# A change to a kernel

A Trainium2 kernel in Tile for eight cores. Each change is traced through the code before it is run; then its result is given, and at the end why.

## The inputs

From the reference program:

~~~python
kernel_name = 'mk_audio_tower_d1_tok_audfeat512_r4_ec619f'
~~~

The reference program's inputs, by name, type and shape, before any split over the cores:

~~~text
x: bfloat16 [32, 125, 64]
L0_tok_kernel: bfloat16 [9, 64, 128]
L0_tok_bias: bfloat16 [128]
L0_attn_Wk: bfloat16 [128, 128]
L0_attn_bk: bfloat16 [128]
L0_attn_Wv: bfloat16 [128, 128]
L0_attn_bv: bfloat16 [128]
L0_attn_Wq: bfloat16 [128, 128]
L0_attn_bq: bfloat16 [128]
L0_attn_Wo: bfloat16 [128, 128]
L0_attn_bo: bfloat16 [128]
L0_ffn_gate_w: bfloat16 [8, 128]
L0_ffn_base_w1: bfloat16 [8, 256, 128]
L0_ffn_spline_w1: bfloat16 [8, 256, 128, 8]
L0_ffn_scaler_w1: bfloat16 [8, 256, 128]
L0_ffn_base_w2: bfloat16 [8, 256, 128]
L0_ffn_spline_w2: bfloat16 [8, 256, 128, 8]
L0_ffn_scaler_w2: bfloat16 [8, 256, 128]
L0_ffn_base_w3: bfloat16 [8, 128, 256]
L0_ffn_spline_w3: bfloat16 [8, 128, 256, 8]
L0_ffn_scaler_w3: bfloat16 [8, 128, 256]
~~~

## The kernel

This version passes the check below.

~~~python
import contextlib
import numpy as np
import concourse.bass as bass
import concourse.tile as tile
from concourse import mybir
from concourse.kernels.custom_comms.mesh import tile_mesh_allgather_device
AF = mybir.ActivationFunctionType
OP = mybir.AluOpType
BF = mybir.dt.bfloat16
FH = mybir.dt.float16
F32 = mybir.dt.float32
I32 = mybir.dt.int32
U32 = mybir.dt.uint32
SH = ("core_a", "core_b", "hbm")
ALL = [list(range(8))]
T = 117
NB = 4
NT = T * NB
E = 8
P = 128
NKA, NKB, NKC = 16, 16, 8
GR = ((0, 64), (64, 96), (96, 112), (112, 120), (120, 128))
def input_shard_spec():
    spec = {"x": (SH, None, None)}
    for w in ("1", "2", "3"):
        spec["L0_ffn_base_w" + w] = (SH, None, None)
        spec["L0_ffn_scaler_w" + w] = (SH, None, None)
        spec["L0_ffn_spline_w" + w] = (SH, None, None, None)
    return spec
def kernel(tc, ins, outs):
    nc = tc.nc
    out = outs[0]
    ctx = contextlib.ExitStack()
    with ctx:
        cst = ctx.enter_context(tc.sbuf_pool(name="cst", bufs=1))
        mw = ctx.enter_context(tc.sbuf_pool(name="mw", bufs=1))
        wstk = contextlib.ExitStack()
        ctx_c = contextlib.ExitStack()
        raw = wstk.enter_context(tc.sbuf_pool(name="raw", bufs=1))
        dp = ctx.enter_context(tc.tile_pool(name="dp", bufs=1, space=bass.MemoryType.DRAM))
        ps = ctx.enter_context(tc.psum_pool(name="ps", bufs=6))
        V = nc.vector
        A = nc.scalar
        G = nc.gpsimd
        PE = nc.tensor
        def psum(shape, dt=F32):
            return ps.tile(shape, dt, tag="ps", name="ps")
        ii = np.arange(T)
        dd = ii[None, :] - ii[:, None]
        mask_np = np.where(dd > 0, 0.1 * np.power(0.9, np.maximum(dd - 1, 0)), 0.0).astype(np.float32)
        cen_np = np.arange(10) - 4.5
        cols = [
            np.eye(P),
            np.pad(mask_np, ((0, P - T), (0, 0))),
            np.tile(np.arange(8)[None, :], (P, 1)),
            np.tile(cen_np[None, :], (P, 1)),
            np.tile(-cen_np[None, :], (P, 1)),
            np.zeros((P, 0)),
            np.zeros((P, 0)),
            np.tile(((7 - np.arange(8)) / 16.0)[None, :], (P, 1)),
            np.tile(np.repeat([lo + 1 for lo, _ in GR], E)[None, :], (P, 1)),
            np.tile(np.repeat([hi - lo for lo, hi in GR], E)[None, :], (P, 1)),
            np.tile(np.array([1e9, 1e9] + [hi - lo + 0.5 for lo, hi in GR] + [0.5])[None, :], (P, 1)),
        ]
        offs = np.cumsum([0] + [c.shape[1] for c in cols])
        ctab = nc.inline_tensor(np.ascontiguousarray(np.concatenate(cols, axis=1).astype(np.float32)))
        cp = cst.tile([P, int(offs[-1])], F32, name="cp")
        itab = nc.inline_tensor(np.concatenate([np.eye(P), np.tile(np.arange(1, 129)[None, :], (P, 1)),
                                                np.pad((dd > 0).astype(np.float32), ((0, P - T), (0, 0)))], axis=1).astype(mybir.dt.np(BF)))
        cb = cst.tile([P, 2 * P + T], BF, name="cb")
        A.dma_start(cb[:], itab[:, :])
        ident = cb[:, 0:P]
        iota1 = cb[:, P:2 * P]
        tri = cb[:T, 2 * P:]
        dw = np.arange(125)[:, None] - np.arange(T)[None, :]
        btab = nc.inline_tensor(((dw >= 0) & (dw < 9)).astype(np.float32))
        band = raw.tile([125, T], F32, name="band")
        def cc(i, p=P):
            return cp[:p, int(offs[i]):int(offs[i + 1])]
        identf = cc(0)
        dmask = cc(1, T)
        iota8 = cc(2)
        cen = cc(3)
        ncen = cc(4)
        ones = cst.tile([P, P], BF, name="ones")
        V.memset(ones[:], 1.0)
        warm = cst.tile([1, 1], F32, name="warm")
        A.activation(warm[:], ones[0:1, 0:1], AF.Silu)
        xd = [raw.tile([125, 2, 128], BF, name="xd%d" % i) for i in range(2)]
        for i in range(2):
            V.memset(xd[i][96:125, :, 64:128], 0.0)
            nc.sync.dma_start(xd[i][:, :, 0:64], ins["x"][2 * i:2 * i + 2].rearrange("b t c -> t b c"))
            A.dma_start(xd[i][0:124, :, 64:128], ins["x"][2 * i:2 * i + 2, 1:125, :].rearrange("b t c -> t b c"))
        kern = raw.tile([P, 4, 128], BF, name="kern")
        kern8 = raw.tile([64, 128], BF, name="kern8")
        kr = ins["L0_tok_kernel"]
        raw1 = raw.tile([P, 2, P, 8], BF, name="raw1")
        raw2 = raw.tile([P, 2, P, 8], BF, name="raw2")
        raw3 = raw.tile([P, 2, P, 8], BF, name="raw3")
        bs = [raw.tile([P, 2, P], BF, name="bs%d" % i) for i in range(3)]
        sc = [raw.tile([P, 2, P], BF, name="sc%d" % i) for i in range(3)]
        def small_w(eng, dst, nm, w, hf):
            src = ins["L0_ffn_%s_w%d" % (nm, w)][0]
            if w < 3:
                eng.dma_start(dst[:, hf], src[P * hf:P * hf + P])
            else:
                eng.dma_start(dst[:], src.rearrange("o (fh i) -> o fh i", i=P))
        S = nc.sync
        A.dma_start(kern8[:], kr[8])
        A.dma_start(band[:], btab[:, :])
        S.dma_start(kern[:], kr[0:8].rearrange("(j two) c f -> (two c) j f", two=2))
        for hf in range(2):
            sl = slice(P * hf, P * hf + P)
            small_w(S, sc[0], "scaler", 1, hf)
            S.dma_start(raw1[:, hf], ins["L0_ffn_spline_w1"][0, sl])
            small_w(S, sc[1], "scaler", 2, hf)
            S.dma_start(raw2[:, hf], ins["L0_ffn_spline_w2"][0, sl])
            small_w(S, bs[0], "base", 1, hf)
            small_w(S, bs[1], "base", 2, hf)
        S.dma_start(cp[:], ctab[:, :])
        small_w(S, sc[2], "scaler", 3, 0)
        small_w(S, bs[2], "base", 3, 0)
        S.dma_start(raw3[:], ins["L0_ffn_spline_w3"][0].rearrange("o (fh i) c -> o fh i c", i=P))
        tokb = raw.tile([T, 128], BF, name="tokb")
        bob = raw.tile([T, 128], BF, name="bob")
        wq_ = raw.tile([P, P], BF, name="wq_")
        wk_ = raw.tile([P, P], BF, name="wk_")
        wv_ = raw.tile([P, P], BF, name="wv_")
        wo_ = raw.tile([P, P], BF, name="wo_")
        bcol = raw.tile([P, 3], BF, name="bcol")
        gw = raw.tile([E, P], BF, name="gw")
        G.dma_start(tokb[:], ins["L0_tok_bias"][:].partition_broadcast(T))
        G.dma_start(bob[:], ins["L0_attn_bo"][:].partition_broadcast(T))
        G.dma_start(wk_[:], ins["L0_attn_Wk"][:, :])
        G.dma_start(wq_[:], ins["L0_attn_Wq"][:, :])
        G.dma_start(wv_[:], ins["L0_attn_Wv"][:, :])
        G.dma_start(wo_[:], ins["L0_attn_Wo"][:, :])
        for j, n in enumerate(("bk", "bq", "bv")):
            G.dma_start(bcol[:, j:j + 1], ins["L0_attn_" + n][:].unsqueeze(1))
        G.dma_start(gw[:], ins["L0_ffn_gate_w"][:, :])
        def small(n, shape, dt=F32):
            return cst.tile(shape, dt, name=n)
        HB = range(2)
        xT, pcs = [], []
        xsq = raw.tile([125, NB, 64], F32, name="xsq")
        xss = small("xss", [125, NB])
        for i in HB:
            sl = slice(2 * i, 2 * i + 2)
            V.tensor_tensor(xsq[:, sl], xd[i][:, :, 0:64], xd[i][:, :, 0:64], op=OP.mult)
            V.tensor_reduce(xss[:, sl], xsq[:, sl], axis=mybir.AxisListType.X, op=OP.add)
        for i in HB:
            pt = psum([P, 2, P], BF)
            for b in range(2):
                PE.transpose(pt[:, b, 0:125], xd[i][:, b], ident[:125, :125])
            xt_ = raw.tile([P, 2, 125], BF, name="xT%d" % i)
            V.tensor_copy(xt_[:], pt[:, :, 0:125])
            xT.append(xt_)
        wE = [cst.tile([P, E, 2, 9, P], BF, name="wE%d" % i) for i in range(2)]
        w3E = [cst.tile([P, E, 9, P], BF, name="w3E%d" % i) for i in range(2)]
        mW = [mw.tile([P, 2, 9, P], BF, name="mW%d" % i, tag="m%d" % i) for i in range(2)]
        mW3 = [mw.tile([P, 9, P], BF, name="mW3%d" % i, tag="n%d" % i) for i in range(2)]
        scT = [raw.tile([P, 2, P], BF, name="scT%d" % i) for i in range(3)]
        def prep_sc(w, js):
            n = len(js)
            pt = psum([P, 2, P], BF)
            for k, j in enumerate(js):
                PE.transpose(pt[:, k], sc[w][:, j], ident[:])
            A.copy(scT[w][:, js[0]:js[0] + n], pt[:, 0:n])
        def prep_bs(w, js):
            pt = psum([P, 2, P], BF)
            for k, j in enumerate(js):
                PE.transpose(pt[:, k], bs[w][:, j], ident[:])
            for k, j in enumerate(js):
                dst = mW[j][:, w, 8] if w < 2 else mW3[j][:, 8]
                A.copy(dst, pt[:, k])
        def prep_spline(w, j):
            src = (raw1, raw2, raw3)[w]
            pt = psum([P, 8, P], BF)
            for c in range(8):
                PE.transpose(pt[:, c], src[:, j, :, c], ident[:])
            dst = mW[j][:, w, 0:8] if w < 2 else mW3[j][:, 0:8]
            V.tensor_tensor(dst, pt[:], scT[w][:, j:j + 1].broadcast_to([P, 8, P]), op=OP.mult)
        cx = ctx_c.enter_context(tc.collective(replica_groups=ALL, shared_outs=[wE[0][:], wE[1][:], w3E[0][:], w3E[1][:]], sems=4))
        PAT = "R p w s o -> S p R w s o"
        pw = psum([T, NB])
        PE.matmul(pw[:], band[:], xss[:], start=True, stop=True)
        prep_sc(0, (0,))
        prep_spline(0, 0)
        prep_sc(1, (0,))
        prep_spline(1, 0)
        prep_bs(0, (0,))
        prep_bs(1, (0,))
        cx.remote_dma_broadcast_einops(wE[0][:], mW[0][:], remote_sem=cx.sems[0], repeat=PAT)
        for i in HB:
            pc = psum([T, 2, P])
            for b in range(2):
                for j in range(4):
                    PE.matmul(pc[:, b], xT[i][:, b, 2 * j:2 * j + T], kern[:, j], start=(j == 0), stop=False)
                PE.matmul(pc[:, b], xT[i][0:64, b, 8:8 + T], kern8[:], start=False, stop=True)
            pcs.append(pc)
        def rsqrt(y, x, tmp):
            V.tensor_scalar(y.bitcast(I32), x.bitcast(I32), -0.5, float(0x5f3759df), op0=OP.mult, op1=OP.add)
            for _ in range(2):
                V.tensor_tensor(tmp, y, y, op=OP.mult)
                V.scalar_tensor_tensor(tmp, tmp, -0.5, x, op0=OP.mult, op1=OP.mult)
                V.scalar_tensor_tensor(y, tmp, 1.5, y, op0=OP.add, op1=OP.mult)
        wr = small("wr", [T, NB])
        wsq = small("wsq", [T, NB])
        wt = small("wt", [T, NB])
        V.tensor_scalar(wsq[:], pw[:], 1e-30, None, op0=OP.max)
        rsqrt(wr[:], wsq[:], wt[:])
        V.scalar_tensor_tensor(wt[:], wr[:], -1e-7, wr[:], op0=OP.mult, op1=OP.mult)
        V.tensor_tensor(wr[:], wr[:], wt[:], op=OP.add)
        V.tensor_scalar(wr[:], wr[:], 1.0, 1.0 / (1.0 + 1e-7), op0=OP.min, op1=OP.mult)
        h, hbo, th1 = [], [], []
        for i in HB:
            t_ = raw.tile([T, 2, P], F32, name="th1_%d" % i)
            for b in range(2):
                A.activation(t_[:, b], pcs[i][:, b], AF.Tanh, scale=wr[:, 2 * i + b:2 * i + b + 1])
            th1.append(t_)
        for i in HB:
            h_ = raw.tile([T, 2, P], F32, name="h%d" % i)
            V.tensor_tensor(h_[:], th1[i][:], tokb[:].unsqueeze(1).broadcast_to([T, 2, P]), op=OP.add)
            V.tensor_scalar(h_[:], h_[:], 0.0, None, op0=OP.max)
            h.append(h_)
        def layernorm(dsts, srcs, n):
            mvs, rss = [], []
            for i in HB:
                st = small("st%s%d" % (n, i), [T, 2, 6])
                mv = small("mv%s%d" % (n, i), [T, 2, 2])
                rs = small("rs%s%d" % (n, i), [T, 2])
                for b in range(2):
                    V.bn_stats(st[:, b], srcs[i][:, b])
                for b in range(2):
                    V.bn_aggr(mv[:, b], st[:, b])
                ve = small("ve%s%d" % (n, i), [T, 2])
                tm = small("tm%s%d" % (n, i), [T, 2])
                V.tensor_scalar(ve[:], mv[:, :, 1], 1e-5, None, op0=OP.add)
                rsqrt(rs[:], ve[:], tm[:])
                mvs.append(mv)
                rss.append(rs)
            for i in HB:
                for b in range(2):
                    V.tensor_scalar(dsts[i][:, b], srcs[i][:, b], mvs[i][:, b, 0:1], rss[i][:, b:b + 1],
                                    op0=OP.subtract, op1=OP.mult)
        xn = [raw.tile([T, 2, P], BF, name="xn%d" % i) for i in HB]
        layernorm(xn, h, "1")
        for i in HB:
            hb_ = raw.tile([T, 2, P], F32, name="hbo%d" % i)
            G.tensor_tensor(hb_[:], h[i][:], bob[:].unsqueeze(1).broadcast_to([T, 2, P]), op=OP.add)
            hbo.append(hb_)
        prep_sc(0, (1,))
        prep_spline(0, 1)
        prep_sc(1, (1,))
        prep_spline(1, 1)
        prep_bs(0, (1,))
        prep_bs(1, (1,))
        cx.remote_dma_broadcast_einops(wE[1][:], mW[1][:], remote_sem=cx.sems[1], repeat=PAT)
        prep_sc(2, (0, 1))
        prep_bs(2, (0, 1))
        for j in range(2):
            prep_spline(2, j)
            cx.remote_dma_broadcast_einops(w3E[j][:], mW3[j][:], remote_sem=cx.sems[2 + j], repeat="R p s o -> S p R s o")
        for i, dst in enumerate((wE[0], wE[1], w3E[0], w3E[1])):
            cx.wait_inc(cx.sems[i], 16, acquire=[dst[:]])
        ctx_c.close()
        wvT = raw.tile([P, P], BF, name="wvT")
        wvo = raw.tile([P, P], BF, name="wvo")
        bvo = raw.tile([1, P], BF, name="bvo")
        gwT = raw.tile([P, E], F32, name="gwT")
        pt = psum([P, P], BF)
        PE.transpose(pt[:], wv_[:], ident[:])
        A.copy(wvT[:], pt[:])
        pt = psum([P, P])
        PE.matmul(pt[:], wvT[:], wo_[:], start=True, stop=True)
        A.copy(wvo[:], pt[:])
        pt = psum([1, P])
        PE.matmul(pt[:], bcol[:, 2:3], wo_[:], start=True, stop=True)
        A.copy(bvo[:], pt[:])
        pt = psum([P, E], BF)
        PE.transpose(pt[:], gw[:], ident[:E, :E])
        V.tensor_copy(gwT[:], pt[:])
        xnT, kT, qT, vo, sT = [], [], [], [], []
        for i in HB:
            pt = psum([P, 2, P], BF)
            for b in range(2):
                PE.transpose(pt[:, b, 0:T], xn[i][:, b], ident[:T, :T])
            t_ = raw.tile([P, 2, T], BF, name="xnT%d" % i)
            A.copy(t_[:], pt[:, :, 0:T])
            xnT.append(t_)
        for i in HB:
            pk = psum([P, 2, T])
            PE.matmul(pk[:], wk_[:], xnT[i][:], start=True, stop=True)
            pq = psum([P, 2, T])
            PE.matmul(pq[:], wq_[:], xnT[i][:], start=True, stop=True)
            k_ = raw.tile([P, 2, T], BF, name="kT%d" % i)
            q_ = raw.tile([P, 2, T], BF, name="qT%d" % i)
            A.activation(k_[:], pk[:], AF.Identity, bias=bcol[:, 0:1])
            V.tensor_scalar(q_[:], pq[:], bcol[:, 1:2], None, op0=OP.add)
            kT.append(k_)
            qT.append(q_)
        for i in HB:
            pS = psum([T, 2, T])
            for b in range(2):
                PE.matmul(pS[:, b], kT[i][:, b], qT[i][:, b], start=True, stop=True)
            s_ = raw.tile([T, 2, T], BF, name="sT%d" % i)
            V.tensor_tensor(s_[:], pS[:], dmask.unsqueeze(1).broadcast_to([T, 2, T]), op=OP.mult)
            sT.append(s_)
            pv = psum([T, 2, P])
            for b in range(2):
                PE.matmul(pv[:, b], xnT[i][:, b], wvo[:], start=True, stop=False)
                PE.matmul(pv[:, b], ones[0:1, 0:T], bvo[:], start=False, stop=True)
            v_ = raw.tile([T, 2, P], BF, name="vo%d" % i)
            A.copy(v_[:], pv[:])
            vo.append(v_)
        acc = cst.tile([T, NB, P], F32, name="acc")
        h2 = [acc[:, 2 * i:2 * i + 2] for i in HB]
        for i in HB:
            pa = psum([T, 2, P])
            for b in range(2):
                PE.matmul(pa[:, b], sT[i][:, b], vo[i][:, b], start=True, stop=True)
            V.tensor_tensor(h2[i], pa[:], hbo[i][:], op=OP.add)
        hd = dp.tile([NT, P], F32, name="hd")
        sp = dp.tile([P, E * 18 * P], BF, name="sp")
        ghd = dp.tile([NT, 2], F32, name="ghd")
        nc.sync.dma_start(hd[:].rearrange("(b t) f -> t b f", b=NB), acc[:])
        ghp = cst.tile([T, NB, 2], F32, name="ghp")
        pwarm = psum([P, 2, P])
        def keep_busy(src, p, n):
            for _ in range(n):
                PE.matmul(pwarm[:], src[:, 0, :] if p == T else src[:, 0:P], src if p == T else src[:, 0:2 * P], start=True, stop=True)
        keep_busy(vo[1][:], T, NKA)
        xt = [raw.tile([T, 2, P], F32, name="xt%d" % i) for i in HB]
        layernorm(xt, h2, "2")
        xtT = raw.tile([P, NB, T], F32, name="xtT")
        xv16 = cst.tile([P, NB, T], FH, name="xv16")
        xb = cst.tile([P, NB, T], BF, name="xb")
        lg = small("lg", [T, NB, E])
        for i in HB:
            sl = slice(2 * i, 2 * i + 2)
            pt = psum([P, 2, T])
            for b in range(2):
                PE.transpose(pt[:, b], xt[i][:, b], identf[:T, :T])
            A.activation(xv16[:, sl], pt[:], AF.Copy, scale=2.5)
            V.tensor_copy(xtT[:, sl], pt[:])
            A.activation(xb[:, sl], pt[:], AF.Silu)
        pg = psum([T, NB, E])
        for b in range(NB):
            pg_last = PE.matmul(pg[:, b], xtT[:, b], gwT[:], start=True, stop=True).ins
        xtb = cst.tile([T, NB, P], BF, name="xtb", tag="xtb")
        for i in HB:
            G.tensor_copy(xtb[:, 2 * i:2 * i + 2], xt[i][:])
        wstk.close()
        wk = ctx.enter_context(tc.sbuf_pool(name="wk", bufs=2, reuse_waits="tile"))
        xs = wk.tile([P, 10, NT], FH, name="xs", tag="xs", bufs=1)
        gfmw = [wk.tile([P, 41, 64], FH, name="gfm%d" % i, tag=("gfm", "gfm2")[i], bufs=1) for i in range(2)]
        gfms = [g_[:, 0:40].rearrange("p (g s) w -> p g s w", g=5) for g_ in gfmw]
        gbmw = wk.tile([P, 11, 64], BF, name="gbm", bufs=1)
        gbm = gbmw[:, 0:10].rearrange("p (g h) w -> p g h w", g=5)
        lstk = contextlib.ExitStack()
        wl = lstk.enter_context(tc.sbuf_pool(name="wl", bufs=4, reuse_waits="tile"))
        ys = [ps.tile([T, NB, P], F32, tag="y%d" % k, name="y%d" % k, bufs=1) for k in range(2)]
        SQ6 = float(6.0 ** -0.5)
        SQ46 = float((4.0 / 6.0) ** 0.5)
        U16 = mybir.dt.uint16
        EPE = mybir.EngineType.PE
        EDV = mybir.EngineType.DVE
        EPL = mybir.EngineType.Pool
        RS = OP.subtract
        class Basis:
            def __init__(self, pool, v16, c0, nci, nact, n):
                self.v16, self.c0, self.nci, self.nact = v16, c0, nci, nact
                self.t, self.a, self.a2, self.s2 = [pool.tile([P, nci, n], FH, name=tg) for tg in ("bt", "ba", "ba2", "bs2")]
            def abs(self):
                absact(self.t, self.v16, self.c0, self.nact)
            def pre(self):
                absdve(self.t, self.v16, self.c0, self.nact, self.nci)
                V.tensor_scalar(self.a[:], self.t[:], 2.0, 2.0, op0=OP.min, op1=RS)
                return V.tensor_scalar(self.t[:], self.t[:], 1.0, 1.0, op0=OP.min, op1=RS).ins
            def sq(self):
                A.activation(self.a2[:], self.a[:], AF.Square, scale=SQ6)
                return A.activation(self.s2[:], self.t[:], AF.Square, scale=SQ46).ins
            def out(self, eng, dst):
                eng.tensor_tensor(dst, self.s2[:], self.a2[:], op=RS)
            def cube(self):
                V.tensor_tensor(self.a2[:], self.a2[:], self.a[:], op=OP.mult)
                V.tensor_tensor(self.s2[:], self.s2[:], self.t[:], op=OP.mult)
        def absact(t, v16, c0, nact):
            for c in range(nact):
                A.activation(t[:, c], v16, AF.Abs, bias=ncen[:, c0 + c:c0 + c + 1])
        def absdve(t, v16, c0, nact, nci):
            for c in range(nact, nci):
                V.tensor_scalar(t[:, c], v16, cen[:, c0 + c:c0 + c + 1], None, op0=RS)
            if nact < nci:
                ti = t[:, nact:].bitcast(U16)
                V.tensor_scalar(ti, ti, 0x7fff, None, op0=OP.bitwise_and)
        cnt = small("cnt", [P, E])
        c8 = small("c8", [P, E])
        ci8 = small("ci8", [P, E], U32)
        top = small("top", [T, NB, E])
        tix = small("tix", [T, NB, E], U32)
        sel = small("sel", [T, NB, E], BF)
        idx = small("idx", [T, NB, 2])
        hif = small("hif", [P, E])
        gd = small("gd", [T, NB, 1])
        nn = small("nn", [T, NB, 2])
        oh = small("oh", [T, NB, 2, E])
        ohs = small("ohs", [T, NB, E], BF)
        csp = small("csp", [T, NB, E], BF)
        eq5 = small("eq5", [P, 5, E])
        tb5 = small("tb5", [P, 5, E])
        base_e = small("base_e", [P, E])
        size_e = small("size_e", [P, E])
        posw = small("posw", [T, NB, E])
        val = small("val", [T, NB, E])
        poh = small("poh", [T, NB, 2, E])
        slot = small("slot", [T, NB, 2])
        ovf = small("ovf", [1, E], I32)
        ovn = small("ovn", [1, 1], I32)
        gh = small("gh", [T, NB, 2])
        gu = small("gu", [T, NB, 2])
        hreg = []
        prp = []
        pcn_last = []
        i8b = cc(2, T).unsqueeze(1).broadcast_to([T, NB, E])
        def bE(x):
            return x[:T].unsqueeze(1).broadcast_to([T, NB, E])
        def gate_top():
            V.tensor_copy(lg[:], pg[:])
            for b in range(NB):
                V.max(top[:, b], lg[:, b])
            V.tensor_tensor(sel[:], lg[:], top[:, :, 1:2].broadcast_to([T, NB, E]), op=OP.is_ge)
        def gate_count():
            pcn = psum([P, E])
            for b in range(NB):
                m = PE.matmul(pcn[:], ones[:T, :], sel[:, b], start=(b == 0), stop=(b == NB - 1))
            pcn_last.append(m.ins)
            return pcn
        def gate_rank(pcn):
            V.tensor_tensor(cnt[:], pcn[:], cc(7), op=OP.add)
            V.max(c8[:], cnt[:])
            V.max_index(ci8[:], c8[:], cnt[:])
            for k in range(2):
                hreg.append(nc.values_load(ci8[0:1, k:k + 1], engines=[EPE, EDV, EPL], min_val=0, max_val=7))
        def fillers():
            for b in range(NB):
                yield V.max_index(tix[:, b], top[:, b], lg[:, b])
            V.tensor_tensor(gd[:], top[:, :, 1:2], top[:, :, 0:1], op=RS)
            A.activation(gd[:], gd[:], AF.Tanh, scale=0.5)
            yield V.tensor_copy(idx[:], tix[:, :, 0:2])
            yield V.tensor_copy(hif[:], ci8[:])
            yield V.tensor_tensor(oh[:], cc(2, T).unsqueeze(1).unsqueeze(1).broadcast_to([T, NB, 2, E]),
                                  idx[:].unsqueeze(3).broadcast_to([T, NB, 2, E]), op=OP.is_equal)
            yield V.tensor_scalar(nn[:, :, 0:1], gd[:], -0.5, 0.5, op0=OP.mult, op1=OP.add)
            yield V.tensor_scalar(nn[:, :, 1:2], gd[:], 0.5, 0.5, op0=OP.mult, op1=OP.add)
            yield V.tensor_tensor(ohs[:], oh[:, :, 0], oh[:, :, 1], op=OP.add)
            yield V.tensor_tensor(eq5[:], hif[:, 2:7].unsqueeze(2).broadcast_to([P, 5, E]),
                                  iota8.unsqueeze(1).broadcast_to([P, 5, E]), op=OP.is_equal)
            for b in range(1, NB):
                yield V.tensor_tensor(csp[:, b], csp[:, b - 1], ohs[:, b - 1], op=OP.add)
            pr = psum([T, NB, E])
            PE.matmul(pr[:], tri[:], ohs[:], start=True, stop=False)
            PE.matmul(pr[:], ones[:T, :T], csp[:], start=False, stop=True)
            yield V.tensor_tensor(tb5[:], eq5[:], cc(8).rearrange("p (r e) -> p r e", e=E), op=OP.mult)
            yield V.tensor_reduce(base_e[:], tb5[:].rearrange("p r e -> p e r"), axis=mybir.AxisListType.X, op=OP.add)
            yield V.tensor_tensor(tb5[:], eq5[:], cc(9).rearrange("p (r e) -> p r e", e=E), op=OP.mult)
            yield V.tensor_reduce(size_e[:], tb5[:].rearrange("p r e -> p e r"), axis=mybir.AxisListType.X, op=OP.add)
            yield V.tensor_copy(posw[:], pr[:])
            for k in range(2):
                yield V.scalar_tensor_tensor(gu[:, :, k], idx[:, :, 0], hif[:T, k:k + 1], nn[:, :, 0], op0=OP.is_equal, op1=OP.mult)
                yield V.scalar_tensor_tensor(gh[:, :, k], idx[:, :, 1], hif[:T, k:k + 1], nn[:, :, 1], op0=OP.is_equal, op1=OP.mult)
            yield V.tensor_tensor(val[:], posw[:], bE(base_e), op=OP.add)
            yield V.tensor_tensor(posw[:], posw[:], bE(size_e), op=OP.is_lt)
            yield V.scalar_tensor_tensor(gh[:], gh[:], -1.0, gu[:], op0=OP.mult, op1=RS)
            yield V.tensor_tensor(val[:], val[:], posw[:], op=OP.mult)
            yield V.tensor_tensor(ovf[:], c8[0:1], cc(10, 1), op=OP.is_gt)
            yield V.tensor_tensor(poh[:], oh[:], val[:].unsqueeze(2).broadcast_to([T, NB, 2, E]), op=OP.mult)
            yield V.tensor_reduce(ovn[:], ovf[:], axis=mybir.AxisListType.X, op=OP.max)
            yield V.tensor_reduce(slot[:], poh[:], axis=mybir.AxisListType.X, op=OP.add)
        fl = fillers()
        def fill(n):
            for _ in range(n):
                next(fl, None)
        xbf = xb[:].rearrange("p b t -> p (b t)")
        xvf = xv16[:].rearrange("p b t -> p (b t)")
        def l1mm(pps, tasks, s, first, last):
            for ti, (reg, ob) in enumerate(tasks):
                for w in range(2):
                    PE.matmul(pps[ti][w][:], wE[ob][:, bass.ds(reg, 1), w, s, :].rearrange("p a o -> p (a o)"),
                              xs[:, s] if s < 8 else xbf, start=first, stop=last)
        def l1ev(pp, ob, i):
            hv = wk.tile([P, NT], F32, name="hv")
            hv16 = wk.tile([P, NT], FH, name="hv16", bufs=3)
            t1 = mw.tile([P, NT], F32, name="t1", tag="n0")
            A.activation(t1[:], pp[0][:], AF.Copy, scale=2.5)
            V.tensor_tensor(hv[:].rearrange("p (j t) -> p j t", j=NB), t1[:].rearrange("p (t j) -> p j t", j=NB),
                            pp[1][:].rearrange("p (t j) -> p j t", j=NB), op=OP.mult)
            V.tensor_scalar(hv16[:], hv[:], -6.0, 6.0, op0=OP.max, op1=OP.min)
            return hv, hv16
        def w3prep(reg, fh, par, split=((G, 0, 10),), ce=V, k=None):
            if k is None:
                wp = mw.tile([P, 13, P], BF, name="wp", tag="m%d" % par)
                wq = wt_pool.tile([P, 10, P], BF, name="wq", bufs=2)
            else:
                r = sv[:, (74 + 23 * k) * P:(97 + 23 * k) * P].rearrange("p (s o) -> p s o", o=P)
                wp, wq = r[:, 0:13], r[:, 13:23]
            wt = wt_pool.tile([P, 10, P], FH, name="wt", bufs=1)
            ce.memset(wp[:, 0:2], 0.0)
            ce.memset(wp[:, 10:12], 0.0)
            ce.tensor_copy(wp[:, 2:10].unsqueeze(1), w3E[fh][:, bass.ds(reg, 1), 0:8])
            ce.tensor_scalar(wp[:, 12:13], w3E[fh][:, bass.ds(reg, 1), 8], -1.0, None, op0=OP.mult)
            for eng, lo, hi in split:
                m = wp[:, 1 + lo:1 + hi]
                eng.tensor_tensor(wt[:, lo:hi], wp[:, lo:hi], wp[:, 2 + lo:2 + hi], op=OP.add)
                eng.tensor_tensor(wt[:, lo:hi], wt[:, lo:hi], m, op=RS)
                eng.tensor_tensor(wq[:, lo:hi], wt[:, lo:hi], m, op=RS)
            return wp, wq
        def every4(f, j):
            return f.rearrange("p (t j) -> p j t", j=NB)[:, j]
        side = []
        def step():
            if side:
                next(side[0], None)
        def weave(it, *hot):
            tail = []
            def one():
                with tc.issue_after(tail[0]):
                    m = next(it, None)
                if m is not None:
                    tail[0] = m.ins
            hook.append((tail, one))
            for h in hot:
                if isinstance(h, int):
                    for _ in range(h):
                        one()
                else:
                    h()
            while next(it, None) is not None:
                pass
            hook.pop()
        hook = []
        def put(*a, **k):
            if not hook:
                PE.matmul(*a, **k)
                return step()
            tail, one = hook[0]
            if tail:
                with tc.issue_after(tail[0]):
                    m = PE.matmul(*a, **k)
                tail[0] = m.ins
            else:
                tail.append(PE.matmul(*a, **k).ins)
            one()
        class L3:
            def __init__(self, y, hvs, ws, nacts, first, last):
                self.y, self.hvs, self.first, self.last = y, hvs, first, last
                self.wp, self.wq = ws
                self.s, self.q = [None, None], [None, None]
                self.nacts = nacts
            def silu(self):
                self.hb = wk.tile([P, NT], BF, name="hb")
                A.activation(self.hb[:], self.hvs[0][:], AF.Silu, scale=0.4)
            def abs(self, g, x=False, k=None):
                if k is not None:
                    f = sv[:, k * 10 * NT:(k + 1) * 10 * NT].bitcast(FH).rearrange("p (c n) -> p c n", n=NT)
                    self.s[g], self.q[g] = f[:, 0:5], f[:, 5:10]
                    absact(self.s[g], self.hvs[1][:], 5 * g, self.nacts[g])
                    return
                if x:
                    two = wk.tile([P, 10, NT], FH, name="two", tag="xs", bufs=1)
                    self.s[g], self.q[g] = two[:, 0:5], two[:, 5:10]
                else:
                    self.s[g] = wt_pool.tile([P, 5, NT], FH, name="ts", bufs=3)
                    self.q[g] = wt_pool.tile([P, 5, NT], FH, name="tq", bufs=3)
                absact(self.s[g], self.hvs[1][:], 5 * g, self.nacts[g])
            def pre(self, g):
                s_ = self.s[g]
                absdve(s_, self.hvs[1][:], 5 * g, self.nacts[g], 5)
                return V.tensor_scalar(s_[:], s_[:], 1.0, 1.0, op0=OP.min, op1=RS).ins
            def sq(self, g):
                A.activation(self.q[g][:], self.s[g][:], AF.Square, scale=SQ6)
            def cube(self, g):
                V.tensor_tensor(self.q[g][:], self.q[g][:], self.s[g][:], op=OP.mult)
            def mm(self, lhs, w, first, fin):
                for b in range(NB):
                    put(self.y[:, b], lhs[:, b * T:b * T + T], w, start=(first and b == 0), stop=(fin and b == NB - 1))
            def mm0(self):
                self.mm(self.hb[:], self.wp[:, 12], self.first, False)
            def tents(self, g, cs=range(5)):
                for c in cs:
                    ci = 5 * g + c
                    if 1 <= ci <= 8:
                        self.mm(self.s[g][:, c], self.wp[:, 1 + ci], False, False)
            def cubes(self, g):
                fin = self.last and g == 1
                for b in range(NB):
                    for c in range(5):
                        put(self.y[:, b], self.q[g][:, c, b * T:b * T + T], self.wq[:, 5 * g + c], start=False,
                                  stop=(fin and b == NB - 1 and c == 4))
        def addy(y, g, dst=None):
            for b in range(NB):
                V.scalar_tensor_tensor((dst or acc2)[:, b], y[:, b], g(b), acc2[:, b], op0=OP.mult, op1=OP.add)
        sv = wE[0][:].rearrange("p e w s o -> p (e w s o)")
        SPR = [(0, 37 * P), (37 * P, 74 * P), (74 * P, 120 * P)]
        SETS = [0, 1, 1, 1, 1]
        def cold_zero():
            G.memset(gbmw[:, 10], 0.0)
            for g_ in gfmw:
                G.memset(g_[:, 40], 0.0)
            G.memset(gbm[:, 1:].rearrange("p g h w -> p (g h w)").bitcast(F32), 0.0)
            for gi in range(1, 5):
                for g_ in gfms:
                    G.memset(g_[:, gi].rearrange("p s w -> p (s w)").bitcast(F32), 0.0)
        def cold_gates():
            for k, g_ in enumerate((Gs, Gb)):
                for b in range(NB):
                    V.tensor_scalar(g_[:, b], iota1[:T], slot[:, b, k:k + 1], nn[:, b, k:k + 1], op0=OP.is_equal, op1=OP.mult)
            V.tensor_tensor(Gs[:], Gs[:], Gb[:], op=OP.add)
            return V.tensor_scalar(Gb[:], Gs[:], 0.0, None, op0=OP.is_gt).ins
        def cold_gather():
            px = psum([P, P])
            for b in range(NB):
                PE.matmul(px[:], xtb[:, b], Gb[:, b], start=(b == 0), stop=(b == NB - 1))
            gx = A.activation(gx16[:], px[:], AF.Copy, scale=2.5).ins
            for gi, (lo, hi) in enumerate(GR):
                o = 64 * SETS[gi]
                A.activation(gbm[:, gi, 0, lo - o:hi - o], px[:, lo:hi], AF.Silu)
            return gx
        def cold_pt():
            ppt = psum([64, 2, NB, P], BF)
            for st_ in range(2):
                for b in range(NB):
                    PE.transpose(ppt[:, st_, b, 0:T], Gs[:, b, 64 * st_:64 * st_ + 64], ident[:T, :T])
            A.copy(PT[:], ppt[:, :, :, 0:T])
        def cold_write(f, half):
            for gi, (lo, hi) in enumerate(GR):
                o = 64 * SETS[gi]
                V.tensor_tensor(gfms[half][:, gi, :, lo - o:hi - o], f.s2[:, :, lo:hi], f.a2[:, :, lo:hi], op=RS)
        def cold_l1(ob):
            p1 = psum([64, 2, 2, P])
            for gi in range(5):
                for s in (8, 0, 1, 2, 3, 4, 5, 6, 7):
                    PE.matmul(p1[:, SETS[gi]], gfms[0][:, gi, s, :] if s < 8 else gbm[:, gi, 0, :],
                              wE[ob][:, bass.ds(cregs[gi], 1), :, s, :].rearrange("p a w o -> p (a w) o"),
                              start=(gi == 0 and s == 8), stop=(gi == 4 and s == 7))
            return p1
        def cold_ev(p1, ob):
            t1 = mw.tile([64, 2, P], F32, name="ct1", tag="n0")
            if ob:
                V.tensor_scalar(t1[:], p1[:, :, 0], 2.5, None, op0=OP.mult)
            else:
                A.activation(t1[:], p1[:, :, 0], AF.Copy, scale=2.5)
            V.tensor_tensor(hg[:, :, ob], t1[:], p1[:, :, 1], op=OP.mult)
        def cold_mid():
            pT = psum([P, 2, 2, 64])
            for ob in range(2):
                for st_ in range(2):
                    PE.transpose(pT[:, ob, st_], hg[:, st_, ob], identf[:64, :64])
            V.tensor_scalar(chv16[:].rearrange("p a (s w) -> p a s w", s=2), pT[:], -6.0, 6.0, op0=OP.max, op1=OP.min)
            for gi, (lo, hi) in enumerate(GR):
                o = 64 * SETS[gi]
                A.activation(gbm[:, gi, :, lo - o:hi - o], pT[:, :, SETS[gi], lo - o:hi - o], AF.Silu, scale=0.4)
        def cold_l3(p3, fh):
            for gi in range(5):
                for sl in (8, 0, 1, 2, 3, 4, 5, 6, 7):
                    k_ = gi * 8 + sl if sl < 8 else gi * 2 + fh
                    yield PE.matmul(p3[:, SETS[gi]], (gfmw[fh] if sl < 8 else gbmw)[:, k_:k_ + 2].rearrange("p a w -> p (a w)"),
                                    w3E[fh][:, bass.ds(cregs[gi], 1), sl, :].rearrange("p a o -> p (a o)"),
                                    start=(gi == 0 and fh == 0 and sl == 8), stop=(gi == 4 and fh == 1 and sl == 7))
        def cold_scatter(p3):
            yc = wk.tile([64, 2, P], BF, name="yc", bufs=1)
            V.tensor_copy(yc[:], p3[0:64])
            p5 = psum([T, NB, P])
            for b in range(NB):
                for st_ in range(2):
                    PE.matmul(p5[:, b], every4(PT[:, st_].rearrange("s b t -> s (b t)"), b), yc[:, st_], start=(st_ == 0), stop=(st_ == 1))
            return p5
        def basis(g):
            return Basis(wl, xvf, 1 + 2 * g, 2, (2, 1, 1, 1)[g], NT)
        def bout(f, g, eng):
            f.out(eng, xs[:, 2 * g:2 * g + 2])
        V.memset(csp[:, 0], 0.0)
        f0, f1 = basis(0), basis(1)
        f0.abs()
        f1.abs()
        gate_top()
        pcn = gate_count()
        with tc.issue_after(pg_last):
            keep_busy(xvf, P, NKC)
        with tc.issue_after(pcn_last[0]):
            keep_busy(xbf, P, NKB)
        f0.pre()
        f0.sq()
        gate_rank(pcn)
        T01 = [(hreg[0], 0), (hreg[1], 0)]
        pps = [[psum([P, NT]) for _ in range(2)] for _ in range(2)]
        l1mm(pps, T01, 8, True, False)
        f2 = basis(2)
        f2.abs()
        f1.pre()
        f1.sq()
        f0.cube()
        bout(f0, 0, G)
        f3 = basis(3)
        f3.abs()
        fill(4)
        f2.pre()
        f2.sq()
        f1.cube()
        bout(f1, 1, G)
        l1mm(pps, T01, 0, False, False)
        l1mm(pps, T01, 1, False, False)
        f3.pre()
        f3.sq()
        f2.cube()
        bout(f2, 2, V)
        l1mm(pps, T01, 2, False, False)
        l1mm(pps, T01, 3, False, False)
        f3.cube()
        bout(f3, 3, V)
        fill(99)
        l1mm(pps, T01, 4, False, False)
        l1mm(pps, T01, 5, False, False)
        l1mm(pps, T01, 6, False, False)
        l1mm(pps, T01, 7, False, True)
        lstk.close()
        wt_pool = ctx.enter_context(tc.sbuf_pool(name="wt", bufs=1, reuse_waits="tile"))
        GG = wt_pool.tile([T, 2, NB, P], BF, name="GG", tag="g2")
        Gs, Gb = GG[:, 0], GG[:, 1]
        PT = mw.tile([64, 2, NB, T], BF, name="PT", tag="n1")
        gx16 = wt_pool.tile([P, P], FH, name="gx16")
        chv16 = wt_pool.tile([P, 2, P], FH, name="chv16")
        def l1all(k):
            pp = [[psum([P, NT]) for _ in range(2)]]
            for si, s_ in enumerate((8, 0, 1, 2, 3, 4, 5, 6, 7)):
                l1mm(pp, [(hreg[k], 1)], s_, si == 0, si == 8)
            return pp[0]
        cold_zero()
        hv0 = l1ev(pps[0], 0, 0)
        gates = cold_gates()
        with tc.issue_after(gates):
            hv1 = l1ev(pps[1], 0, 1)
        pp2 = l1all(0)
        gx = cold_gather()
        pp3 = l1all(1)
        acc2 = acc
        for lo, hi in SPR:
            nc.sync.dma_start(sp[:, lo:hi], sv[:, lo:hi])
        nc.sync.dma_start(acc2[:], hd[:].rearrange("(p j) f -> p j f", j=NB))
        nc.sync.dma_start(ghd[:].rearrange("(b t) k -> t b k", b=NB), gh[:])
        nc.sync.dma_start(ghp[:], ghd[:].rearrange("(p j) k -> p j k", j=NB))
        NA = (3, 3)
        t0 = L3(ys[0], hv0, w3prep(hreg[0], 0, 0), NA, True, False)
        cf = Basis(wt_pool, gx16[:], 1, 8, 2, P)
        cf.abs()
        cf.pre()
        cf.sq()
        t0.silu()
        t0.abs(0)
        t1_ = L3(ys[1], hv1, w3prep(hreg[1], 0, 1), NA, True, False)
        t1_.silu()
        cf.cube()
        cold_write(cf, 0)
        t0.pre(0)
        t0.sq(0)
        hv2 = l1ev(pp2, 1, 0)
        cregs = [nc.values_load(ci8[0:1, k:k + 1], engines=[EPE], min_val=0, max_val=7) for k in range(2, 7)]
        c10 = cold_l1(0)
        cold_pt()
        hg = wt_pool.tile([64, 2, 2, P], F32, name="hg", tag="g2")
        with tc.issue_after(gx):
            t0.abs(1)
        t0.pre(1)
        t0.cube(0)
        t0.mm0()
        t0.tents(0)
        t0.cubes(0)
        c11 = cold_l1(1)
        t0.sq(1)
        t0.cube(1)
        cold_ev(c10, 0)
        with tc.issue_after(gx):
            t1_.abs(0)
        t1_.pre(0)
        t1_.sq(0)
        t1_.cube(0)
        hv3 = l1ev(pp3, 1, 1)
        cold_ev(c11, 1)
        cold_mid()
        t1_.abs(1, True)
        t1_.pre(1)
        t1_.sq(1)
        t1_.cube(1)
        t0.tents(1)
        t0.cubes(1)
        ova = nc.values_load(ovn[0:1, 0:1], min_val=0, max_val=1)
        t2 = L3(ys[0], hv2, w3prep(hreg[0], 1, 0, ((G, 0, 10),), G, 0), NA, False, True)
        t2.abs(0, k=0)
        t2.abs(1, k=1)
        cg = Basis(wt_pool, chv16[:, 0], 1, 8, 2, P)
        cg.abs()
        cpre0 = cg.pre()
        csq0 = cg.sq()
        cg.cube()
        cold_write(cg, 0)
        t1_.mm0()
        t1_.tents(0)
        t1_.cubes(0)
        t1_.tents(1)
        t1_.cubes(1)
        t2.silu()
        t2.pre(0)
        t2.sq(0)
        with tc.issue_after(cpre0):
            t2.cube(0)
        t2.pre(1)
        with tc.issue_after(csq0):
            t2.sq(1)
        t2.cube(1)
        cg = Basis(wt_pool, chv16[:, 1], 1, 8, 4, P)
        cg.abs()
        cpre = cg.pre()
        csq = cg.sq()
        cg.cube()
        cold_write(cg, 1)
        p3 = psum([P, 2, P])
        t2.mm0()
        t2.tents(0)
        t2.cubes(0)
        weave(cold_l3(p3, 0), lambda: t2.tents(1), lambda: t2.cubes(1))
        t3 = L3(ys[1], hv3, w3prep(hreg[1], 1, 1, ((G, 0, 10),), G, 1), (3, 0), False, True)
        t3.abs(0)
        t3.silu()
        with tc.issue_after(cpre):
            t3.pre(0)
        with tc.issue_after(csq):
            t3.sq(0)
        t3.cube(0)
        t3.abs(1)
        last = t3.pre(1)
        t3.sq(1)
        t3.cube(1)
        t3.mm0()
        t3.tents(0, (1, 2))
        weave(cold_l3(p3, 1), lambda: t3.tents(0, (3, 4)), 10, lambda: t3.cubes(0))
        t3.tents(1)
        p5 = cold_scatter(p3)
        with tc.issue_after(last):
            addy(ys[0], lambda b: ghp[:, b, 0:1])
        V.tensor_tensor(acc2[:], acc2[:], p5[:], op=OP.add)
        t3.cubes(1)
        res = cst.tile([T, NB, P], BF, name="res", tag="xtb")
        addy(ys[1], lambda b: ghp[:, b, 1:2], res)
        allr = [wk.tile([T, E, 2, P], BF, name="allr%d" % i, tag=("gfm", "gfm2")[i], bufs=1) for i in range(2)]
        fin = ctx.enter_context(tc.collective(replica_groups=ALL, shared_outs=[a_[:] for a_ in allr], sems=2))
        with tc.If(ova > 0):
            og = small("og", [T, NB, 2])
            ogr = small("ogr", [T, NB])
            ogt = small("ogt", [T, NB])
            er = small("er", [P, 1])
            ogp = small("ogp", [T, NB])
            addy(ys[1], lambda b: ghp[:, b, 1:2])
            V.tensor_tensor(poh[:], oh[:], posw[:].unsqueeze(2).broadcast_to([T, NB, 2, E]), op=OP.mult)
            V.tensor_reduce(og[:], poh[:], axis=mybir.AxisListType.X, op=OP.add)
            V.tensor_scalar(og[:], og[:], -1.0, 1.0, op0=OP.mult, op1=OP.add)
            V.tensor_tensor(og[:], og[:], nn[:], op=OP.mult)
            for lo, hi in SPR:
                nc.sync.dma_start(sv[:, lo:hi], sp[:, lo:hi])
            xs = wk.tile([P, 8, NT], FH, name="xs", tag="xs", bufs=1)
            for g in range(4):
                f = Basis(wt_pool, xvf, 1 + 2 * g, 2, 2, NT)
                f.abs()
                f.pre()
                f.sq()
                f.cube()
                bout(f, g, G)
            with tc.For_i(2, 8) as it:
                fr = nc.values_load(ovf[0:1, bass.ds(it, 1)], min_val=0, max_val=1)
                with tc.If(fr > 0):
                    reg = nc.values_load(ci8[0:1, bass.ds(it, 1)], engines=[EPE, EDV], min_val=0, max_val=7)
                    V.tensor_copy(er[:], hif[:, bass.ds(it, 1)])
                    V.scalar_tensor_tensor(ogr[:], idx[:, :, 0], er[:T, 0:1], og[:, :, 0], op0=OP.is_equal, op1=OP.mult)
                    V.scalar_tensor_tensor(ogt[:], idx[:, :, 1], er[:T, 0:1], og[:, :, 1], op0=OP.is_equal, op1=OP.mult)
                    V.scalar_tensor_tensor(ogr[:], ogr[:], -1.0, ogt[:], op0=OP.mult, op1=RS)
                    for ob in range(2):
                        pp = [[psum([P, NT]) for _ in range(2)]]
                        for si, s_ in enumerate((8, 0, 1, 2, 3, 4, 5, 6, 7)):
                            l1mm(pp, [(reg, ob)], s_, si == 0, si == 8)
                        tt = L3(ys[0], l1ev(pp[0], ob, ob), w3prep(reg, ob, ob), (2, 2), ob == 0, ob == 1)
                        tt.silu()
                        tt.mm0()
                        for g in range(2):
                            tt.abs(g)
                            tt.pre(g)
                            tt.sq(g)
                            tt.tents(g)
                            tt.cube(g)
                            tt.cubes(g)
                    nc.sync.dma_start(ghd[:, 0:1].rearrange("(b t) k -> t (b k)", b=NB), ogr[:])
                    nc.sync.dma_start(ogp[:], ghd[:, 0:1].rearrange("(p j) k -> p (j k)", j=NB))
                    addy(ys[0], lambda b: ogp[:, b:b + 1])
            V.tensor_copy(res[:], acc2[:])
        for i in range(2):
            fin.remote_dma_broadcast_einops(allr[i][:], res[:, 2 * i:2 * i + 2], remote_sem=fin.sems[i], repeat="R p b f -> S p R b f")
        rows = out[:, :, :].rearrange("b t f -> (b t) f").rearrange("(r p j) f -> p r j f", r=E, j=NB)
        for i in range(2):
            fin.wait_inc(fin.sems[i], 16, acquire=[allr[i][:]])
            (nc.sync, A)[i].dma_start(rows[:, :, 2 * i:2 * i + 2], allr[i][:])
~~~

## The check

Each version is built for the chip and then run in the instruction-level simulator with its race detector on. The run must end, and the outputs must be finite and agree with the reference within bounds. A version can fail by a data race, a semaphore race, a deadlock, NaN or inf, wrong values, a read of memory that it has not written, or a refusal by the build. The simulator fills memory that was never written with NaN and refuses most reads of bytes that still belong to an earlier tile. Tile gives a tile its slot at its first write; tiles of one tag take their slots in the order in which the code first writes them, while other ready work may be reordered; a deadlock over slots is found when the kernel is built.

## Change 1, to the kernel above

~~~diff
--- before.py
+++ after.py
@@ -19,7 +19,7 @@
 E = 8
 P = 128
 NKA, NKB, NKC = 16, 16, 8
-GR = ((0, 64), (64, 96), (96, 112), (112, 120), (120, 128))
+GR = ((0, 8), (64, 68), (96, 98), (112, 114), (120, 122))
 def input_shard_spec():
     spec = {"x": (SH, None, None)}
     for w in ("1", "2", "3"):
~~~

### Trace

1. The diff has one hunk, the constant `GR`. The old spans tile 0..128 with widths 64, 32, 16, 8, 8. The new spans are (0,8), (64,68), (96,98), (112,114), (120,122), with widths 8, 4, 2, 2, 2. `GR` feeds constant columns 8, 9 and 10 (`lo + 1`, `hi - lo`, `hi - lo + 0.5`). It also feeds the column slices in `cold_gather`, `cold_write` and `cold_mid`, which touch `gbm`, `gfms[0]` and `gfms[1]`. No shape, pool tag, semaphore or PSUM tile changes.

2. Constant table. Column 8 repeats five values over E=8, giving 40 columns, and column 9 does the same. Column 10 has 2+5+1 = 8 columns. The widths of `cp` are unchanged. The base values are 1, 65, 97, 113, 121, as before. This closes without trouble.

3. Do slots stay distinct and in range? `val = posw + base_e`, then `posw = posw < size_e`, and the two are multiplied. For rank-2 expert, positions 0..7 give slots 1..8; for the last one, positions 0..1 give 121..122. `iota1` holds 1..128, exact in BF. Surplus tokens get `val` 0, which matches no entry of `iota1`. The unused slots leave zero columns in `Gb` and `Gs`, and both tiles are written over all 128 columns by `cold_gates`. This closes at the `tensor_scalar(g_[:, b], iota1[:T], ...)` line.

4. Does overflow detection follow? `cnt` is the count plus at most 7/16. Count 8 gives at most 8.4375, which is not above 8.5, while count 9 is above it. With 468 tokens at two selections each, the cold experts are likely to exceed widths 8, 4, 2, 2, 2, so `ova` becomes 1 and the `tc.If` body runs. That body recomputes surplus tokens from `posw` and `og`. Whether it is numerically right matters only if the cold path before it survives.

5. Are all columns read by the cold path still written? The zeroing is in `cold_zero`:
   - `G.memset(gbmw[:, 10], 0.0)` and `G.memset(g_[:, 40], 0.0)` cover the pad rows.
   - `G.memset(gbm[:, 1:]...)` covers groups 1..4 of `gbm`.
   - `for gi in range(1, 5)` covers groups 1..4 of both `gfms`.
   Group 0 is zeroed nowhere. That was sound while group 0's span was 64 wide, since its data writes filled all 64 columns.

6. Group 0 data writes, by hand, gi=0, lo=0, hi=8, `SETS[0]`=0, o=0:
   - `A.activation(gbm[:, gi, 0, lo - o:hi - o], px[:, lo:hi], AF.Silu)` writes `gbm[:, 0, 0, 0:8]`.
   - `V.tensor_tensor(gfms[half][:, gi, :, lo - o:hi - o], ...)` writes `gfms[0][:, 0, 0:8, 0:8]`.
   Columns 8..63 of group 0 receive nothing. For gi=1, o=64, so columns 0..4 are written over a zeroed group; for gi=4, columns 56..58 likewise. Groups 1..4 close at their memsets.

7. Reader: `cold_l1(0)`, first trip gi=0, s=8, uses `gbm[:, gi, 0, :]` as stationary operand, all 64 columns. Of these, 56 columns have no writer. The next trips s=0..7 use `gfms[0][:, 0, s, :]`, again 64 columns with 8 written. Could an earlier tile's values stand there under the same name? `gfmw` and `gbmw` come from `wk`, opened after `wstk.close()`, with bufs=1; the tags' only later users are the `allr` tiles, at the end. No earlier line writes these tiles except `cold_zero`. So the read hits bytes never written as this tile, in space where `raw` tiles such as `raw1` (4096 bytes each) probably lay.

8. Does any branch avoid the read? `cold_l1(0)` is called unconditionally in the main flow, before `ova` is loaded. The gate data choose only `cregs`, never the stationary columns. The read happens on every schedule.

9. Later places. If the read were let through, rows 8..63 of `p1[:, 0]` would be undefined and pass through `hg`, `cold_mid` and `cold_l3` to `yc`; zero entries of `PT` would not cancel NaN there. `cold_l3` with gi=0 also reads `gbmw[:, 0:2]` and `gfmw` rows with the same gaps, as do the second `cold_l1` and half 1. NaN would therefore follow, but only behind the read itself.

10. Weighing. The routing arithmetic and the thresholds adapt to the new widths, and groups 1..4 are protected by memsets. Group 0 is not: its zero fill is missing because its span was assumed to fill all 64 columns. The certain first event is the matmul in `cold_l1(0)` reading unwritten columns 8..63 of `gbm[:, 0, 0]`. Stale bytes from the earlier pool make a refused read the forecast, with NaN as the alternative label.

Verdict before the run: it reads memory that it has not written, or goes out of bounds (chance of passing: 3 in 100).

### Result

The version read memory that it had not written, or went out of bounds.

~~~text
concourse.bass_interp.WorkerFailure: Worker process crashed during simulation: 4 (exit code 1), 5 (exit code 1)
Worker 4 raised RuntimeError: Attempt to read data for sbuf tensor gbm_568 (id: 104) accessed memory that's potentially conflicting with
- gw_164 (line 131, id: 31)
- xsq_175 (line 145, id: 32)
(The other workers' errors are in this exception's `raised`, and on stderr.)
~~~

## Trying a fix

Steps 5 to 7 found this fault. Worker 4 refuses a read of `gbm_568` whose bytes may still belong to `gw_164` and `xsq_175`, tiles of the closed `raw` pool. `cold_zero` must also clear group 0 of `gbm` and both `gfms`.

~~~diff
--- before.py
+++ after.py
@@ -608,6 +608,6 @@
             for g_ in gfmw:
                 G.memset(g_[:, 40], 0.0)
-            G.memset(gbm[:, 1:].rearrange("p g h w -> p (g h w)").bitcast(F32), 0.0)
-            for gi in range(1, 5):
+            G.memset(gbm[:, 0:].rearrange("p g h w -> p (g h w)").bitcast(F32), 0.0)
+            for gi in range(5):
                 for g_ in gfms:
                     G.memset(g_[:, gi].rearrange("p s w -> p (s w)").bitcast(F32), 0.0)
~~~

All 64 columns of group 0 get zeros before `cold_gather`, `cold_write` and `cold_mid` write their eight, so `cold_l1` and `cold_l3` read only written bytes, and unused slots stay finite. No tile grows. The remaining risk is the `tc.If(ova > 0)` body, which the narrow spans now make likely to run: restored weights, a rebuilt `xs` and surplus gates must agree with the reference. Its arithmetic traces correctly, so a pass is more likely than not. Chance of passing: 84 in 100.

The patched version passed the check.

The run confirms that with group 0 cleared nothing unwritten is read and the outputs agree; the patched version was not run on a chip. It cures the fault and keeps all of `GR`. It gives up no needed overlap: group 0's writes now follow three memsets, an order that the zeros require. The result does not say whether the `tc.If(ova > 0)` body ran, so "likely to run" stays unproven.

## Why change 1 failed

The rule that decides is the checker's: a tile may not be read as a matmul operand where only an earlier tile wrote. The kernel before the change also left group 0 out of the memsets; the span `(0, 64)` protected it, because the data writes filled all 64 columns. The message does not name the reading instruction; the gi=0, s=8 matmul of `cold_l1(0)` is the likely one.

A chip would multiply stale bytes. Group 0's unused columns reach only unused slot rows. What `cold_l1` makes of them is not copied on into `gbm` or `gfms`; what `cold_l3` makes of them meets zeros in `PT`, so there finite garbage cancels and a NaN or inf does not. Whether one arises was not run.

The trace in hindsight. The forecast was right, and the patched version bears steps 5 to 7 out: clearing group 0 was enough.

Step 6 says "columns 0..4 are written" and "columns 56..58"; the slices are 0:4 and 56:58, so columns 0..3 and 56..57. Step 7 says "No earlier line writes these tiles except `cold_zero`"; `cold_gather` and `cold_write(cf, 0)` also write before `cold_l1(0)`, though not columns 8..63.

Step 7's `raw1` was a guess; the message names other tiles. Step 4's "likely to exceed" was a guess about the data. Step 9's NaN was reached by no run. Its route from rows 8..63 of `p1[:, 0]` to `yc` is false: after `hg`, `cold_mid` writes `gbm` and `cold_write` writes `gfms` only at columns `lo - o:hi - o`, so those rows go no further than `chv16` and the basis computed from it; what would reach rows 8..63 of `yc` is `cold_l3`'s own read of the unwritten columns.

To carry over. When a span table that also sets write slices is shrunk, check each full-width read against the memsets: a group left out of zeroing because its data used to fill it now has unwritten columns.
